# A change to a kernel

A Trainium2 kernel in raw Bass for eight cores. Each change is traced through the code before it is run; then its result is given, and at the end why.

## The inputs

From the reference program:

~~~python
kernel_name = 'mk_seq_postln_d1_jaxref_2048_cf7bdc'
def setup_inputs(seed: int = 0):
    np.random.seed(seed)
    _w = jnp.asarray
    def _L0_attn_setup():
        import jax, jax.numpy as jnp
        import numpy as np
        B, S, D = (2, 2048, 2048)
        H, HD = (16, 128)
        SCALE = 1.0 / np.sqrt(HD)
        key = jax.random.key(seed)
        ks = jax.random.split(key, 5)
        return {'Q_input': jax.random.normal(ks[0], (B, S, D), dtype=jnp.float32), 'Wq': jax.random.normal(ks[1], (D, H * HD), dtype=jnp.float32) * D ** (-0.5), 'Wk': jax.random.normal(ks[2], (D, HD), dtype=jnp.float32) * D ** (-0.5), 'Wv': jax.random.normal(ks[3], (D, HD), dtype=jnp.float32) * D ** (-0.5), 'Wo': jax.random.normal(ks[4], (H * HD, D), dtype=jnp.float32) * (H * HD) ** (-0.5)}
    _L0_attn_in = _L0_attn_setup()
    def _L0_ffn_setup():
        import jax, jax.numpy as jnp
        import numpy as np
        DIM_IN = 2048
        DIM_HIDDEN = 8192
        key = jax.random.key(seed)
        k_x, k_g, k_u, k_d = jax.random.split(key, 4)
        s_in = 1.0 / np.sqrt(DIM_IN)
        s_hid = 1.0 / np.sqrt(DIM_HIDDEN)
        x = jax.random.normal(k_x, (4, 2048, DIM_IN), dtype=jnp.float32)
        w_gate = jax.random.uniform(k_g, (DIM_HIDDEN, DIM_IN), jnp.float32, -s_in, s_in)
        w_up = jax.random.uniform(k_u, (DIM_HIDDEN, DIM_IN), jnp.float32, -s_in, s_in)
        w_down = jax.random.uniform(k_d, (DIM_IN, DIM_HIDDEN), jnp.float32, -s_hid, s_hid)
        return {'x': x, 'w_gate': w_gate, 'w_up': w_up, 'w_down': w_down}
    _L0_ffn_in = _L0_ffn_setup()
    _d = {
        "L0_attn_Q_input": _L0_attn_in["Q_input"],
        "L0_attn_Wq": _L0_attn_in["Wq"],
        "L0_attn_Wk": _L0_attn_in["Wk"],
        "L0_attn_Wv": _L0_attn_in["Wv"],
        "L0_attn_Wo": _L0_attn_in["Wo"],
        "L0_ffn_w_gate": _L0_ffn_in["w_gate"],
        "L0_ffn_w_up": _L0_ffn_in["w_up"],
        "L0_ffn_w_down": _L0_ffn_in["w_down"],
    }
    _x0 = _d["L0_attn_Q_input"]
    _d["L0_attn_Q_input"] = jax.random.normal(jax.random.fold_in(jax.random.key(seed), 1), (4, 4096, 2048), dtype=_x0.dtype)
    del _x0
    return _d
~~~

## The kernel

This version passes the check below.

~~~python
import numpy as np
import concourse.bass as bass
import concourse.mybir as mybir
from contextlib import ExitStack
F32 = mybir.dt.float32
BF16 = mybir.dt.bfloat16
I32 = mybir.dt.int32
AF = mybir.ActivationFunctionType
ALU = mybir.AluOpType
AP = bass.AP
D = 2048
T = 2048
KT = 16
H = 16
NB = 4
NPAIR = 1024
PSLOT = 10
VW = 130
Q3_AT = 5
RING = 4
NUNIT = 96
SCALE = float(1.0 / np.sqrt(128.0))
EPS = 1e-5
MAGIC = 1597463007.0
CHUNKS = [0, 1, 4, 2, 5, 3, 6, 7]
SEM_NAMES = [
    "d_hn0", "d_hn1", "d_ht", "d_hl", "d_wk", "d_wv",
    "d_wq0", "d_wq1", "d_wq2", "d_wq3", "d_wq4", "d_wq5", "d_wq6", "d_wq7",
    "d_wq8", "d_wq9", "d_wq10", "d_wq11", "d_wq12", "d_wq13", "d_wq14", "d_wq15",
    "d_xa0", "d_xa1", "d_xa2", "d_xa3",
    "d_xt00", "d_xt01", "d_xt10", "d_xt11", "d_xt20", "d_xt21",
    "d_x0", "d_x1", "d_x2", "d_x3", "d_y1f0", "d_y1f1", "d_y1f2", "d_y1f3", "d_y1b",
    "d_y1T0", "d_y1T1", "d_y1T2", "d_y1T3",
    "d_w0", "d_w1", "d_w2", "d_w3",
    "d_r20", "d_r21", "d_r22", "d_r23", "d_r24", "d_r25", "d_r26", "d_r27",
    "d_out0", "d_out1", "d_out2", "d_out3", "d_out4", "d_out5", "d_out6", "d_out7",
    "d_outl",
    "s_init", "s_k", "s_kf", "s_v", "s_vn", "s_q", "s_qf",
    "s_st", "s_exp", "s_pv", "s_rcp", "s_hn",
    "s_wo", "s_r1v", "s_bn", "s_ag", "s_nw", "s_sd1", "s_rr1", "s_nm1", "s_y1", "s_y1b",
    "s_gate", "s_up", "s_silu", "s_gated", "s_du", "s_down", "s_r2v",
    "s_bn2", "s_ag2", "s_sd", "s_rr", "s_rst2", "s_y2", "s_y2d",
]
def wo_slot(gp):
    gg, o = divmod(gp - 267, 16)
    if gg < 0 or o == 15:
        return gg, ()
    return gg, (0, 1) if o == 0 else (o + 1,)
def q_slot(gp):
    f, o = divmod(gp - 8, 16)
    if f < 0 or f > 15 or o == 15:
        return f, ()
    return f, (0, 1) if o == 0 else (o + 1,)
def last_pairs(gp):
    idx, p = divmod(gp, 16)
    if idx == 0 or p < 2:
        return (gp - 2,) if gp >= 2 else ()
    if p < Q3_AT:
        return ()
    k = 2 * (p - Q3_AT)
    if k > p - 2:
        return (gp - 2,)
    return tuple(idx * 16 + c for c in (k, k + 1) if c <= p - 2)
def build():
    nc = bass.Bass("TRN2", target_bir_lowering=False)
    xt_h = nc.dram_tensor("xt_h", [8 * 128, KT * 512], F32, kind="ExternalInput")
    xn_h = nc.dram_tensor("xn_h", [T, D], F32, kind="ExternalInput")
    wkv_h = nc.dram_tensor("wkv_h", [128, KT * 256], F32, kind="ExternalInput")
    wq_h = nc.dram_tensor("wq_h", [16 * 128, KT * 128], F32, kind="ExternalInput")
    wo_h = nc.dram_tensor("wo_h", [16 * 128, D], F32, kind="ExternalInput")
    wf_h = nc.dram_tensor("wf_h", [NUNIT * 128, 4096], F32, kind="ExternalInput")
    ho_hbm = nc.dram_tensor("ho_hbm", [64 * 512, 128], BF16, kind="Internal")
    y1f_hbm = nc.dram_tensor("y1f_hbm", [T, D], F32, kind="Internal")
    y1b_hbm = nc.dram_tensor("y1b_hbm", [T, D], BF16, kind="Internal")
    y_h = nc.dram_tensor("y_h", [T, D], F32, kind="ExternalOutput")
    with ExitStack() as ctx:
        E = ctx.enter_context
        QHY = E(nc.sbuf_tensor("QHY", [128, 32768], BF16))
        WB = E(nc.sbuf_tensor("WB", [128, 32768], BF16))
        KV = E(nc.sbuf_tensor("KV", [128, 4096 + 32 * VW], BF16))
        PX = E(nc.sbuf_tensor("PX", [128, 28672], BF16))
        SR = E(nc.sbuf_tensor("SR", [128, 512], F32))
        RC = E(nc.sbuf_tensor("RC", [128, 512], F32))
        RCP = E(nc.sbuf_tensor("RCP", [128, 8], F32))
        BN1 = E(nc.sbuf_tensor("BN1", [128, 24], F32))
        MV1 = E(nc.sbuf_tensor("MV1", [128, 2], F32))
        BN2 = E(nc.sbuf_tensor("BN2", [128, 192], F32))
        MV2 = E(nc.sbuf_tensor("MV2", [128, 16], F32))
        RS1 = E(nc.sbuf_tensor("RS1", [128, 1], F32))
        RS2 = E(nc.sbuf_tensor("RS2", [128, 8], F32))
        SD2 = E(nc.sbuf_tensor("SD2", [128, 8], F32))
        EPT = E(nc.sbuf_tensor("EPT", [128, 1], F32))
        SD1 = E(nc.sbuf_tensor("SD1", [128, 1], F32))
        NM1 = E(nc.sbuf_tensor("NM1", [128, 1], F32))
        NM2 = E(nc.sbuf_tensor("NM2", [128, 8], F32))
        NVE = E(nc.sbuf_tensor("NVE", [128, 8], F32))
        NTI = E(nc.sbuf_tensor("NTI", [128, 8], I32))
        NTT = E(nc.sbuf_tensor("NTT", [128, 8], F32))
        stA = E(nc.psum_tensor("stA", [128, 1024], F32))
        stB = E(nc.psum_tensor("stB", [128, 1024], F32))
        ho0 = E(nc.psum_tensor("ho0", [128, 512], F32))
        ho1 = E(nc.psum_tensor("ho1", [128, 512], F32))
        hoC = E(nc.psum_tensor("hoC", [128, 512], F32))
        wop = E(nc.psum_tensor("wop", [128, 512], F32))
        S = {n: E(nc.semaphore(n)) for n in SEM_NAMES}
        PXf = PX[:, :].bitcast(F32)
        WBf = WB[:, :].bitcast(F32)
        st2 = (stA, stB)
        ho2 = (ho0, ho1)
        bank = (stA[:, 0:512], stA[:, 512:1024], stB[:, 0:512], stB[:, 512:1024],
                ho0[:, :], ho1[:, :], hoC[:, :], wop[:, :])
        hn = (SR[:, :].bitcast(BF16)[:, 0:512], RC[:, :].bitcast(BF16)[:, 0:512])
        silub = (SR[:, :], RC[:, :])
        def xc(slot, i):
            return PX[:, slot * 8192 + i * 512: slot * 8192 + (i + 1) * 512]
        def wkv(i, v):
            return PX[:, 24576 + v * 2048 + i * 128: 24576 + v * 2048 + (i + 1) * 128]
        def wq(f, i):
            return WB[:, f * 2048 + i * 128: f * 2048 + (i + 1) * 128]
        def wo(f, a, b):
            return WB[:, f * 2048 + a: f * 2048 + b]
        def qhy(f, a, b):
            return QHY[:, f * 2048 + a: f * 2048 + b]
        def kt_ap(t):
            return KV[:, t * 128:(t + 1) * 128]
        def vn_ap(t):
            return KV[:, 4096 + t * VW: 4096 + t * VW + 129]
        def pt_ap(gp, sub, qt):
            a = (gp % PSLOT) * 1024 + sub * 512 + qt * 128
            return PX[:, a:a + 128]
        def r1(row, a, b):
            o = 5120 + (row % 4) * 2048
            return PXf[:, o + a:o + b]
        Y1B = PX[:, 26624:28672]
        def unit(n, a, b):
            o = (n % RING) * 4096
            return PX[:, o + a:o + b]
        def gated(j, a, b):
            if j < 8:
                return KV[:, j * 1024 + a: j * 1024 + b]
            return PX[:, 18432 + (j - 8) * 1024 + a: 18432 + (j - 8) * 1024 + b]
        def r2(tt, a, b):
            return WBf[:, tt * 2048 + a: tt * 2048 + b]
        block = E(nc.Block())
        @block.gpsimd
        def _(e):
            e.dma_start(PX[:, 24576:26624], wkv_h[:, 0:2048]).then_inc(S["d_wk"], 16)
            for qr in range(4):
                e.dma_start(PX[:, qr * 2048:(qr + 1) * 2048],
                            xt_h[0:128, qr * 2048:(qr + 1) * 2048]
                            ).then_inc(S["d_xa%d" % qr], 16)
            e.dma_start(PX[:, 26624:28672], wkv_h[:, 2048:4096]).then_inc(S["d_wv"], 16)
            for f in range(16):
                e.dma_start(WB[:, f * 2048:(f + 1) * 2048],
                            wq_h[f * 128:(f + 1) * 128, :]).then_inc(S["d_wq%d" % f], 16)
            for ci, c in enumerate(CHUNKS):
                slot = ci % 3
                if ci == 0:
                    continue
                if ci >= 3:
                    if CHUNKS[ci - 3] < 3:
                        e.wait_ge(S["s_q"], 16 * (CHUNKS[ci - 3] + 1))
                    else:
                        e.wait_ge(S["s_v"], ci - 2)
                for hf in range(2):
                    e.dma_start(PX[:, slot * 8192 + hf * 4096: slot * 8192 + (hf + 1) * 4096],
                                xt_h[c * 128:(c + 1) * 128, hf * 4096:(hf + 1) * 4096]
                                ).then_inc(S["d_xt%d%d" % (slot, hf)], 16)
            for idx in range(64):
                e.wait_ge(S["s_hn"], 2 * (idx + 1))
                e.dma_start(AP(ho_hbm, idx * 65536, [[128, 128], [16384, 4], [1, 128]]),
                            hn[idx % 2].rearrange("p (a b) -> p a b", a=4)
                            ).then_inc(S["d_hn%d" % (idx % 2)], 16)
                if idx < 16:
                    e.wait_ge(S["s_q"], 48 + idx + 1)
                    e.dma_start(WB[:, idx * 2048:(idx + 1) * 2048],
                                wo_h[idx * 128:(idx + 1) * 128, :]
                                ).then_inc(S["d_wq%d" % idx], 16)
            for n in range(2 * NUNIT):
                if n == 0:
                    e.wait_ge(S["s_pv"], NPAIR)
                    e.wait_ge(S["d_hl"], 64)
                if n == 2:
                    e.wait_ge(S["d_y1f0"], 64)
                if n == 3:
                    e.wait_ge(S["d_y1f1"], 64)
                if n >= RING:
                    qq, r = divmod(n - RING, 24)
                    if r < 16:
                        e.wait_ge(S["s_up"], (qq * 16 + r + 1) * 2)
                    elif r % 2 == 0:
                        e.wait_ge(S["s_du"], qq * 4 + (r - 16) // 2 + 1)
                    else:
                        e.wait_ge(S["s_down"], (qq * 4 + (r - 16) // 2 + 1) * 8)
                u = n % NUNIT
                e.dma_start(unit(n, 0, 4096), wf_h[u * 128:(u + 1) * 128, :]
                            ).then_inc(S["d_w%d" % (n % RING)], 16)
        @block.sync
        def _(e):
            def turn_heads(lo, hi):
                for idx in range(lo, hi):
                    b, h = divmod(idx, 16)
                    e.wait_ge(S["d_hn%d" % (idx % 2)], 16 * (idx // 2 + 1))
                    e.dma_start(qhy(h, b * 512, (b + 1) * 512),
                                ho_hbm[idx * 512:(idx + 1) * 512, :],
                                transpose=True).then_inc(S["d_ht" if h < 15 else "d_hl"], 16)
            turn_heads(0, 16)
            e.wait_ge(S["s_q"], 64)
            for row in range(4):
                e.dma_start(r1(row, 0, 2048), xn_h[row * 128:(row + 1) * 128, :]
                            ).then_inc(S["d_x%d" % row], 16)
            for row in range(16):
                if row == 0:
                    turn_heads(16, 21)
                elif row < 11:
                    turn_heads(17 + 4 * row, 21 + 4 * row)
                elif row == 11:
                    turn_heads(61, 64)
                e.wait_ge(S["s_y1"], row + 1)
                e.dma_start(y1f_hbm[row * 128:(row + 1) * 128, :], r1(row, 0, 2048)
                            ).then_inc(S["d_y1f%d" % (row % 4)], 16)
                e.wait_ge(S["s_y1b"], row + 1)
                e.dma_start(y1b_hbm[row * 128:(row + 1) * 128, :], Y1B
                            ).then_inc(S["d_y1b"], 16)
                if 1 <= row and row + 3 < 16:
                    e.wait_ge(S["d_y1f%d" % ((row - 1) % 4)], 16 * ((row - 1) // 4 + 1))
                    e.dma_start(r1(row + 3, 0, 2048), xn_h[(row + 3) * 128:(row + 4) * 128, :]
                                ).then_inc(S["d_x%d" % ((row + 3) % 4)], 16)
                if row % 4 == 3:
                    b = row // 4
                    e.wait_ge(S["d_y1b"], 16 * (row + 1))
                    for i in range(KT):
                        e.dma_start(qhy(i, b * 512, (b + 1) * 512),
                                    y1b_hbm[b * 512:(b + 1) * 512, i * 128:(i + 1) * 128],
                                    transpose=True).then_inc(S["d_y1T%d" % b], 16)
            e.wait_ge(S["s_wo"], 48 + 16)
            for k in range(4):
                e.wait_ge(S["d_y1f%d" % k], 64)
            for tt in range(8):
                e.dma_start(r2(tt, 0, 2048), y1f_hbm[tt * 128:(tt + 1) * 128, :]
                            ).then_inc(S["d_r2%d" % tt], 16)
            for tt in range(8):
                e.wait_ge(S["s_y2"], tt + 1)
                e.dma_start(y_h[tt * 128:(tt + 1) * 128, :], r2(tt, 0, 2048)
                            ).then_inc(S["d_out%d" % tt], 16)
            for tt in range(8):
                e.wait_ge(S["d_out%d" % tt], 16)
                e.dma_start(r2(tt, 0, 2048), y1f_hbm[(8 + tt) * 128:(9 + tt) * 128, :]
                            ).then_inc(S["d_r2%d" % tt], 16)
            for tt in range(7):
                e.wait_ge(S["s_y2"], 8 + tt + 1)
                e.dma_start(y_h[(8 + tt) * 128:(9 + tt) * 128, :], r2(tt, 0, 2048)
                            ).then_inc(S["d_out%d" % tt], 16)
            e.wait_ge(S["s_y2d"], 1)
            e.dma_start(y_h[15 * 128:16 * 128, 1024:2048], r2(7, 1024, 2048)
                        ).then_inc(S["d_outl"], 16)
            e.wait_ge(S["s_y2"], 16)
            e.dma_start(y_h[15 * 128:16 * 128, 0:1024], r2(7, 0, 1024)
                        ).then_inc(S["d_out7"], 16)
            for tt in range(8):
                e.wait_ge(S["d_out%d" % tt], 32)
            e.wait_ge(S["d_outl"], 16)
        @block.tensor
        def _(e):
            def qk(gp):
                idx, p = divmod(gp, 16)
                b, h = divmod(idx, 16)
                if gp >= 2:
                    e.wait_ge(S["s_exp"], gp - 1)
                if gp == 768:
                    e.wait_ge(S["s_qf"], 64)
                for sub in range(2):
                    t = 2 * p + sub
                    mm = e.matmul(st2[p % 2][:, sub * 512:(sub + 1) * 512], kt_ap(t),
                                  qhy(h, b * 512, (b + 1) * 512), start=True, stop=True)
                mm.then_inc(S["s_st"], 1)
            e.wait_ge(S["d_wk"], 16)
            for ci, c in enumerate(CHUNKS):
                slot = ci % 3
                if ci >= 1:
                    e.wait_ge(S["s_kf"], ci)
                for i in range(KT):
                    if ci == 0:
                        if i % 4 == 0:
                            e.wait_ge(S["d_xa%d" % (i // 4)], 16)
                    elif i % 8 == 0:
                        e.wait_ge(S["d_xt%d%d" % (slot, i // 8)],
                                  16 * (ci // 3 + (1 if slot else 0)))
                    mm = e.matmul(ho0[:, :], wkv(i, 0), xc(slot, i),
                                  start=(i == 0), stop=(i == KT - 1))
                mm.then_inc(S["s_k"], 1)
                if ci == 7:
                    e.wait_ge(S["s_qf"], 48)
                    for gp in range(2):
                        qk(gp)
                if ci == 0:
                    e.wait_ge(S["d_wv"], 16)
                if ci >= 1:
                    e.wait_ge(S["s_vn"], ci)
                for i in range(KT):
                    for j in range(4):
                        mm = e.matmul(ho1[:, j * 128:(j + 1) * 128],
                                      xc(slot, i)[:, j * 128:(j + 1) * 128], wkv(i, 1),
                                      start=(i == 0 and j == 0), stop=(i == KT - 1),
                                      skip_group_check=True)
                mm.then_inc(S["s_v"], 1)
                if c < 3:
                    for f in range(16):
                        gq = c * 16 + f
                        if c == 0:
                            e.wait_ge(S["d_wq%d" % f], 16)
                        if gq >= 4:
                            e.wait_ge(S["s_qf"], gq - 3)
                        for i in range(KT):
                            mm = e.matmul(bank[gq % 4], wq(f, i), xc(slot, i),
                                          start=(i == 0), stop=(i == KT - 1))
                        mm.then_inc(S["s_q"], 1)
            e.wait_ge(S["s_kf"], 8)
            e.wait_ge(S["s_vn"], 8)
            e.wait_ge(S["s_init"], 1)
            def pv_main(gp):
                idx, p = divmod(gp, 16)
                if p == 0 and idx >= 2:
                    e.wait_ge(S["s_hn"], 2 * (idx - 1))
                for sub in range(2):
                    t = 2 * p + sub
                    for qt in range(3):
                        e.matmul(ho2[idx % 2][:, qt * 129:(qt + 1) * 129],
                                 pt_ap(gp, sub, qt), vn_ap(t),
                                 start=(t == 0 and qt == 0), stop=(t == 31),
                                 skip_group_check=True)
            def pv_last(gp):
                idx, p = divmod(gp, 16)
                if p == 0 and idx >= 1:
                    e.wait_ge(S["s_hn"], 2 * idx)
                for sub in range(2):
                    t = 2 * p + sub
                    mm = e.matmul(hoC[:, 0:129], pt_ap(gp, sub, 3), vn_ap(t),
                                  start=(t == 0), stop=(t == 31))
                mm.then_inc(S["s_pv"], 1)
            def q_mm(f, i):
                if f >= 1 and i == 0:
                    e.wait_ge(S["s_qf"], 48 + f)
                mm = e.matmul(wop[:, :], wq(f, i), xc(2, i),
                              start=(i == 0), stop=(i == KT - 1))
                if i == KT - 1:
                    mm.then_inc(S["s_q"], 1)
            def wo_mm(gg, f):
                row, dc = divmod(gg, 4)
                if gg == 0:
                    e.wait_ge(S["d_wq%d" % f], 32)
                if f == 0:
                    if gg == 0:
                        e.wait_ge(S["s_qf"], 64)
                    if gg % 16 == 0:
                        e.wait_ge(S["d_ht"], 15 * (gg + 16))
                    if gg >= 1:
                        e.wait_ge(S["s_r1v"], gg)
                if f == 15 and gg % 16 == 0:
                    e.wait_ge(S["d_hl"], gg + 16)
                mm = e.matmul(wop[:, :], qhy(f, row * 128, (row + 1) * 128),
                              wo(f, dc * 512, (dc + 1) * 512),
                              start=(f == 0), stop=(f == 15))
                if f == 15:
                    mm.then_inc(S["s_wo"], 1)
            for gp in range(NPAIR):
                idx, p = divmod(gp, 16)
                b, h = divmod(idx, 16)
                if gp >= 2:
                    qk(gp)
                if gp >= 2:
                    pv_main(gp - 2)
                for g3 in last_pairs(gp):
                    pv_last(g3)
                fq, ks = q_slot(gp)
                for i in ks:
                    q_mm(fq, i)
                gg, fs = wo_slot(gp)
                for f in fs:
                    wo_mm(gg, f)
            for gp in (NPAIR - 2, NPAIR - 1):
                e.wait_ge(S["s_exp"], gp + 1)
                pv_main(gp)
                for g3 in last_pairs(gp + 2):
                    pv_last(g3)
            for f in range(6, 16):
                wo_mm(47, f)
            e.wait_ge(S["d_ht"], 16 * 60)
            for qt in range(4):
                for f in range(16):
                    if qt == 0 and f == 15:
                        e.wait_ge(S["d_hl"], 16 * 4)
                    for dc in range(4):
                        bk = (qt % 2) * 4 + dc
                        if f == 0 and qt == 1 and bk == 7:
                            e.wait_ge(S["s_r1v"], 48)
                        if f == 0 and qt >= 2:
                            e.wait_ge(S["s_r1v"], 48 + (qt - 2) * 4 + dc + 1)
                        mm = e.matmul(bank[bk],
                                      qhy(f, 1536 + qt * 128, 1536 + (qt + 1) * 128),
                                      wo(f, dc * 512, (dc + 1) * 512),
                                      start=(f == 0), stop=(f == 15))
                        if f == 15:
                            mm.then_inc(S["s_wo"], 1)
            def down_by_tile(qq):
                n = qq * 24 + 22
                for u in range(2):
                    e.wait_ge(S["d_w%d" % ((n + u) % RING)], 16 * ((n + u) // RING + 1))
                for tt in range(8):
                    e.wait_ge(S["s_r2v"], (qq * 4 + 2) * 8 + tt + 1)
                    for u in range(2):
                        for hh in range(8):
                            mm = e.matmul(bank[tt],
                                          gated(u * 8 + hh, tt * 128, (tt + 1) * 128),
                                          unit(n + u, hh * 512, (hh + 1) * 512),
                                          start=(u == 0 and hh == 0),
                                          stop=(u == 1 and hh == 7))
                        if u == 0 and tt == 7:
                            mm.then_inc(S["s_du"], 1)
                    mm.then_inc(S["s_down"], 1)
            for blk in range(2):
                e.wait_ge(S["d_y1T%d" % (2 * blk)], 256)
                e.wait_ge(S["d_y1T%d" % (2 * blk + 1)], 256)
                for q in range(4):
                    qq = blk * 4 + q
                    for j in range(16):
                        n = qq * 24 + j
                        e.wait_ge(S["d_w%d" % (n % RING)], 16 * (n // RING + 1))
                        for tc in range(2):
                            pi = (qq * 16 + j) * 2 + tc
                            pr = pi % 4
                            if j < 2:
                                if qq == 0:
                                    e.wait_ge(S["s_r1v"], 48 + (12 if pr < 2 else 16))
                                else:
                                    e.wait_ge(S["s_r2v"], (qq - 1) * 32 + 24 + 2 * pr + 2)
                            else:
                                e.wait_ge(S["s_gated"], pi - 3)
                            ta = blk * 1024 + tc * 512
                            for i in range(KT):
                                mm = e.matmul(bank[2 * pr], unit(n, i * 128, (i + 1) * 128),
                                              qhy(i, ta, ta + 512),
                                              start=(i == 0), stop=(i == KT - 1))
                            mm.then_inc(S["s_gate"], 1)
                            for i in range(KT):
                                mm = e.matmul(bank[2 * pr + 1],
                                              unit(n, 2048 + i * 128, 2048 + (i + 1) * 128),
                                              qhy(i, ta, ta + 512),
                                              start=(i == 0), stop=(i == KT - 1))
                            mm.then_inc(S["s_up"], 1)
                    for dc in range(4):
                        if q == 3 and dc == 3:
                            down_by_tile(qq)
                            continue
                        for u in range(2):
                            n = qq * 24 + 16 + dc * 2 + u
                            e.wait_ge(S["d_w%d" % (n % RING)], 16 * (n // RING + 1))
                            if dc == 0:
                                e.wait_ge(S["s_gated"], qq * 32 + 16 * (u + 1))
                            for tt in range(8):
                                if u == 0:
                                    if dc == 0:
                                        e.wait_ge(S["s_gated"], qq * 32 + 28 + tt // 2 + 1)
                                    else:
                                        e.wait_ge(S["s_r2v"], (qq * 4 + dc - 1) * 8 + tt + 1)
                                for hh in range(8):
                                    mm = e.matmul(bank[tt],
                                                  gated(u * 8 + hh, tt * 128, (tt + 1) * 128),
                                                  unit(n, hh * 512, (hh + 1) * 512),
                                                  start=(u == 0 and hh == 0),
                                                  stop=(u == 1 and hh == 7))
                                if u == 1:
                                    mm.then_inc(S["s_down"], 1)
                                elif tt == 7:
                                    mm.then_inc(S["s_du"], 1)
        @block.scalar
        def _(e):
            for gp in range(NPAIR):
                idx, p = divmod(gp, 16)
                e.wait_ge(S["s_st"], gp + 1)
                if gp >= PSLOT:
                    e.wait_ge(S["s_pv"], gp - PSLOT + 1)
                e.activation(PX[:, (gp % PSLOT) * 1024:(gp % PSLOT + 1) * 1024], st2[p % 2][:, :],
                             AF.Exp, scale=SCALE).then_inc(S["s_exp"], 1)
            for qt in range(4):
                row = 12 + qt
                e.wait_ge(S["s_ag"], row + 1)
                e.activation(SD1[:, :], MV1[:, 1:2], AF.Sqrt, bias=EPT[:, :]
                             ).then_inc(S["s_sd1"], 1)
                e.wait_ge(S["s_nm1"], qt + 1)
                e.wait_ge(S["d_y1b"], 16 * row)
                e.activation(Y1B, r1(row, 0, 2048), AF.Identity,
                             scale=RS1[:, :], bias=NM1[:, :]).then_inc(S["s_y1b"], 1)
                e.activation(r1(row, 0, 2048), r1(row, 0, 2048), AF.Identity,
                             scale=RS1[:, :], bias=NM1[:, :]).then_inc(S["s_y1"], 1)
            e.wait_ge(S["d_hn0"], 16 * 32)
            e.wait_ge(S["d_hn1"], 16 * 32)
            for blk in range(2):
                for pl in range(128):
                    pi = blk * 128 + pl
                    e.wait_ge(S["s_gate"], pi + 1)
                    if pi >= 2:
                        e.wait_ge(S["s_gated"], pi - 1)
                    e.activation(silub[pi % 2], bank[2 * (pi % 4)], AF.Silu
                                 ).then_inc(S["s_silu"], 1)
                for tt in range(8):
                    last = blk == 1 and tt == 7
                    e.wait_ge(S["s_ag2"], blk * 8 + tt + 1)
                    e.activation(SD2[:, tt:tt + 1], MV2[:, 2 * tt + 1:2 * tt + 2], AF.Sqrt,
                                 bias=EPT[:, :]).then_inc(S["s_sd"], 1)
                    e.wait_ge(S["s_rst2"], blk * 8 + tt + 1)
                    e.activation(r2(tt, 0, 1024 if last else 2048),
                                 r2(tt, 0, 1024 if last else 2048), AF.Identity,
                                 scale=RS2[:, tt:tt + 1], bias=NM2[:, tt:tt + 1]
                                 ).then_inc(S["s_y2"], 1)
        @block.vector
        def _(e):
            e.memset(AP(KV, 4096 + 128, [[4096 + 32 * VW, 128], [VW, 32]]), 1.0
                     ).then_inc(S["s_init"], 1)
            e.memset(EPT[:, :], EPS).then_inc(S["s_init"], 1)
            nw = [0]
            def newton(var, y, n):
                ve, ti, t = NVE[:, 0:n], NTI[:, 0:n], NTT[:, 0:n]
                e.tensor_scalar(ve, var, EPS, None, ALU.add).then_inc(S["s_nw"], 1)
                nw[0] += 1
                e.wait_ge(S["s_nw"], nw[0])
                e.tensor_scalar(ti, ve.bitcast(I32), 1, None, ALU.logical_shift_right
                                ).then_inc(S["s_nw"], 1)
                nw[0] += 1
                e.wait_ge(S["s_nw"], nw[0])
                e.tensor_scalar(y.bitcast(I32), ti, -1.0, MAGIC, ALU.mult, ALU.add
                                ).then_inc(S["s_nw"], 1)
                nw[0] += 1
                for _ in range(4):
                    e.wait_ge(S["s_nw"], nw[0])
                    e.tensor_tensor(t, y, y, ALU.mult).then_inc(S["s_nw"], 1)
                    nw[0] += 1
                    e.wait_ge(S["s_nw"], nw[0])
                    e.scalar_tensor_tensor(t, t, -0.5, ve, ALU.mult, ALU.mult
                                           ).then_inc(S["s_nw"], 1)
                    nw[0] += 1
                    e.wait_ge(S["s_nw"], nw[0])
                    e.scalar_tensor_tensor(y, t, 1.5, y, ALU.add, ALU.mult
                                           ).then_inc(S["s_nw"], 1)
                    nw[0] += 1
                e.wait_ge(S["s_nw"], nw[0])
            for ci, c in enumerate(CHUNKS):
                e.wait_ge(S["s_k"], ci + 1)
                e.tensor_copy(KV[:, c * 512:(c + 1) * 512], ho0[:, :]).then_inc(S["s_kf"], 1)
                e.wait_ge(S["s_v"], ci + 1)
                e.tensor_copy(AP(KV, 4096 + 4 * c * VW, [[4096 + 32 * VW, 128], [VW, 4], [1, 128]]),
                              AP(ho1, 0, [[512, 128], [128, 4], [1, 128]])
                              ).then_inc(S["s_vn"], 1)
                if c < 3:
                    for f in range(16):
                        gq = c * 16 + f
                        e.wait_ge(S["s_q"], gq + 1)
                        e.tensor_copy(qhy(f, c * 512, (c + 1) * 512), bank[gq % 4]
                                      ).then_inc(S["s_qf"], 1)
            def ln_row(row):
                e.wait_ge(S["s_bn"], 4 * (row + 1))
                if row >= 1:
                    e.wait_ge(S["s_y1"], row)
                e.bn_aggr(MV1[:, :], BN1[:, :]).then_inc(S["s_ag"], 1)
                e.wait_ge(S["s_ag"], row + 1)
                newton(MV1[:, 1:2], RS1[:, :], 1)
                e.tensor_scalar(r1(row, 0, 2048), r1(row, 0, 2048), MV1[:, 0:1], RS1[:, :],
                                ALU.subtract, ALU.mult).then_inc(S["s_y1"], 1)
                if row >= 1:
                    e.wait_ge(S["d_y1b"], 16 * row)
                e.wait_ge(S["s_y1"], row + 1)
                e.tensor_copy(Y1B, r1(row, 0, 2048)).then_inc(S["s_y1b"], 1)
            def wo_evac(gg):
                row, dc = divmod(gg, 4)
                e.wait_ge(S["s_wo"], gg + 1)
                if dc == 0:
                    e.wait_ge(S["d_x%d" % (row % 4)], 16 * (row // 4 + 1))
                a = r1(row, dc * 512, (dc + 1) * 512)
                e.tensor_tensor(a, wop[:, :], a, ALU.add).then_inc(S["s_r1v"], 1)
                e.wait_ge(S["s_r1v"], gg + 1)
                e.bn_stats(BN1[:, dc * 6:(dc + 1) * 6], a).then_inc(S["s_bn"], 1)
                if dc == 3:
                    ln_row(row)
            def ho_norm(idx):
                r0 = 4 * (idx % 2)
                ho = ho2[idx % 2]
                e.wait_ge(S["s_pv"], 16 * (idx + 1))
                e.reciprocal(RCP[:, r0 + 3:r0 + 4], hoC[:, 128:129]).then_inc(S["s_rcp"], 1)
                e.reciprocal(RCP[:, r0:r0 + 3], AP(ho, 128, [[512, 128], [129, 3]])
                             ).then_inc(S["s_rcp"], 1)
                if idx >= 2:
                    e.wait_ge(S["d_hn%d" % (idx % 2)], 16 * (idx // 2))
                e.wait_ge(S["s_rcp"], 2 * idx + 1)
                e.tensor_scalar(hn[idx % 2][:, 384:512], hoC[:, 0:128],
                                RCP[:, r0 + 3:r0 + 4], None, ALU.mult).then_inc(S["s_hn"], 1)
                e.wait_ge(S["s_rcp"], 2 * idx + 2)
                e.tensor_tensor(hn[idx % 2][:, 0:384].rearrange("p (a b) -> p a b", a=3),
                                AP(ho, 0, [[512, 128], [129, 3], [1, 128]]),
                                AP(RCP, r0, [[8, 128], [1, 3], [0, 128]]),
                                ALU.mult).then_inc(S["s_hn"], 1)
            for gp in range(NPAIR):
                idx, p = divmod(gp, 16)
                b, h = divmod(idx, 16)
                if p == 2 and idx >= 1:
                    ho_norm(idx - 1)
                fq, ks = q_slot(gp)
                if ks and ks[-1] == 15:
                    e.wait_ge(S["s_q"], 48 + fq + 1)
                    e.tensor_copy(qhy(fq, 1536, 2048), wop[:, :]).then_inc(S["s_qf"], 1)
                gg, fs = wo_slot(gp)
                if fs and fs[-1] == 15:
                    wo_evac(gg)
            ho_norm(63)
            wo_evac(47)
            for qt in range(4):
                row = 12 + qt
                for dc in range(4):
                    g = qt * 4 + dc
                    e.wait_ge(S["s_wo"], 48 + g + 1)
                    if dc == 0:
                        e.wait_ge(S["d_x%d" % (row % 4)], 16 * (row // 4 + 1))
                    a = r1(row, dc * 512, (dc + 1) * 512)
                    e.tensor_tensor(a, bank[(qt % 2) * 4 + dc], a, ALU.add
                                    ).then_inc(S["s_r1v"], 1)
                    e.wait_ge(S["s_r1v"], 48 + g + 1)
                    e.bn_stats(BN1[:, dc * 6:(dc + 1) * 6], a).then_inc(S["s_bn"], 1)
                e.wait_ge(S["s_bn"], 4 * (row + 1))
                e.wait_ge(S["s_y1"], row)
                e.bn_aggr(MV1[:, :], BN1[:, :]).then_inc(S["s_ag"], 1)
                e.wait_ge(S["s_sd1"], qt + 1)
                e.reciprocal(RS1[:, :], SD1[:, :]).then_inc(S["s_rr1"], 1)
                e.wait_ge(S["s_rr1"], qt + 1)
                e.scalar_tensor_tensor(NM1[:, :], MV1[:, 0:1], -1.0, RS1[:, :],
                                       ALU.mult, ALU.mult).then_inc(S["s_nm1"], 1)
            for blk in range(2):
                for q in range(4):
                    qq = blk * 4 + q
                    if qq >= 1:
                        e.wait_ge(S["s_down"], qq * 32)
                    for j in range(16):
                        for tc in range(2):
                            pi = (qq * 16 + j) * 2 + tc
                            e.wait_ge(S["s_silu"], pi + 1)
                            e.wait_ge(S["s_up"], pi + 1)
                            if pi == 16:
                                for k in range(4):
                                    e.wait_ge(S["d_y1f%d" % k], 64)
                                e.wait_ge(S["s_y1b"], 16)
                            e.tensor_tensor(gated(j, tc * 512, (tc + 1) * 512), silub[pi % 2],
                                            bank[2 * (pi % 4) + 1], ALU.mult
                                            ).then_inc(S["s_gated"], 1)
                    for dc in range(4):
                        for tt in range(8):
                            dn = (qq * 4 + dc) * 8 + tt
                            e.wait_ge(S["s_down"], dn + 1)
                            if q == 0 and dc == 0:
                                e.wait_ge(S["d_r2%d" % tt], 16 * (blk + 1))
                            a = r2(tt, dc * 512, (dc + 1) * 512)
                            e.tensor_tensor(a, bank[tt], a, ALU.add).then_inc(S["s_r2v"], 1)
                            if q == 3:
                                e.wait_ge(S["s_r2v"], dn + 1)
                                o = (tt * 4 + dc) * 6
                                e.bn_stats(BN2[:, o:o + 6], a).then_inc(S["s_bn2"], 1)
                            if q == 3 and dc == 3:
                                e.wait_ge(S["s_bn2"], blk * 32 + 24 + tt + 1)
                                e.bn_aggr(MV2[:, 2 * tt:2 * tt + 2], BN2[:, tt * 24:(tt + 1) * 24]
                                          ).then_inc(S["s_ag2"], 1)
                            if q == 3 and dc == 3:
                                k = blk * 8 + tt + 1
                                e.wait_ge(S["s_sd"], k)
                                e.reciprocal(RS2[:, tt:tt + 1], SD2[:, tt:tt + 1]
                                             ).then_inc(S["s_rr"], 1)
                                e.wait_ge(S["s_rr"], k)
                                e.scalar_tensor_tensor(NM2[:, tt:tt + 1], MV2[:, 2 * tt:2 * tt + 1],
                                                       -1.0, RS2[:, tt:tt + 1], ALU.mult, ALU.mult
                                                       ).then_inc(S["s_rst2"], 1)
            e.wait_ge(S["s_ag2"], 16)
            e.tensor_scalar(r2(7, 1024, 2048), r2(7, 1024, 2048), MV2[:, 14:15], RS2[:, 7:8],
                            ALU.subtract, ALU.mult).then_inc(S["s_y2d"], 1)
    return nc
def tile_pm(w):
    R, C = w.shape
    n = R // 128
    return np.ascontiguousarray(w.reshape(n, 128, C).transpose(1, 0, 2).reshape(128, n * C))
def make_core_inputs(wq, wk, wv, wo, wg, wu, wd):
    out = {}
    kv = np.stack([wk.reshape(KT, 128, 128), wv.reshape(KT, 128, 128)], axis=0)
    out["wkv_h"] = np.ascontiguousarray(kv.transpose(2, 0, 1, 3).reshape(128, KT * 256))
    out["wq_h"] = np.ascontiguousarray(
        wq.reshape(KT, 128, 16, 128).transpose(2, 1, 0, 3).reshape(16 * 128, KT * 128))
    out["wo_h"] = wo
    gu = np.stack([wg.reshape(4, 16, 128, KT, 128), wu.reshape(4, 16, 128, KT, 128)], axis=2)
    gu = gu.transpose(0, 1, 5, 2, 4, 3).reshape(4, 16, 128, 4096)
    dn = wd.reshape(4, 512, 4, 2, 8, 128).transpose(2, 0, 3, 5, 4, 1).reshape(4, 8, 128, 4096)
    out["wf_h"] = np.ascontiguousarray(
        np.concatenate([gu, dn], axis=1).reshape(NUNIT * 128, 4096))
    return out
def make_xt(xb, half):
    other = 1 - half
    xperm = np.concatenate([xb[half * 2048:(half + 1) * 2048],
                            xb[other * 2048:(other + 1) * 2048]], axis=0)
    return np.ascontiguousarray(
        xperm.reshape(8, 512, KT, 128).transpose(0, 3, 2, 1).reshape(8 * 128, KT * 512))
def kernel(L0_attn_Q_input, L0_attn_Wq, L0_attn_Wk, L0_attn_Wv, L0_attn_Wo,
           L0_ffn_w_gate, L0_ffn_w_up, L0_ffn_w_down):
    from concourse.bass_utils import run_bass_kernel_spmd
    x = np.ascontiguousarray(np.asarray(L0_attn_Q_input, dtype=np.float32))
    wq = np.ascontiguousarray(np.asarray(L0_attn_Wq, dtype=np.float32))
    wk = np.ascontiguousarray(np.asarray(L0_attn_Wk, dtype=np.float32))
    wv = np.ascontiguousarray(np.asarray(L0_attn_Wv, dtype=np.float32))
    wo = np.ascontiguousarray(np.asarray(L0_attn_Wo, dtype=np.float32))
    wg = np.ascontiguousarray(np.asarray(L0_ffn_w_gate, dtype=np.float32))
    wu = np.ascontiguousarray(np.asarray(L0_ffn_w_up, dtype=np.float32))
    wd = np.ascontiguousarray(np.asarray(L0_ffn_w_down, dtype=np.float32))
    shared = make_core_inputs(wq, wk, wv, wo, wg, wu, wd)
    in_maps = []
    for core in range(8):
        b, half = core // 2, core % 2
        m = dict(shared)
        m["xt_h"] = make_xt(x[b], half)
        m["xn_h"] = np.ascontiguousarray(x[b, half * 2048:(half + 1) * 2048])
        in_maps.append(m)
    nc = build()
    res = run_bass_kernel_spmd(nc, in_maps, core_ids=list(range(8)))
    out = np.empty((4, 4096, 2048), dtype=np.float32)
    for core in range(8):
        b, half = core // 2, core % 2
        out[b, half * 2048:(half + 1) * 2048] = np.asarray(
            res.results[core]["y_h"], dtype=np.float32)
    return out
~~~

## The check

Each version is built for the chip and then run in the instruction-level simulator with its race detector on. The run must end, and the outputs must be finite and agree with the reference within bounds. A version can fail by a data race, a semaphore race, a deadlock, NaN or inf, wrong values, a read of memory that it has not written, or a refusal by the build. The simulator fills memory that was never written with NaN and refuses most reads of bytes that still belong to an earlier tile.

## Change 1, to the kernel above

~~~diff
--- before.py
+++ after.py
@@ -23,13 +23,16 @@
 EPS = 1e-5
 MAGIC = 1597463007.0
 CHUNKS = [0, 1, 4, 2, 5, 3, 6, 7]
+LOADS = [1, 4, 7, 2, 5, 3, 6]
+SLOT = {0: 0, 1: 1, 4: 2, 2: 0, 5: 1, 3: 2, 6: 0, 7: 3}
+USE = {1: 1, 4: 1, 7: 1, 2: 1, 5: 2, 3: 2, 6: 2}
 SEM_NAMES = [
     "d_hn0", "d_hn1", "d_ht", "d_hl", "d_wk", "d_wv",
     "d_wq0", "d_wq1", "d_wq2", "d_wq3", "d_wq4", "d_wq5", "d_wq6", "d_wq7",
     "d_wq8", "d_wq9", "d_wq10", "d_wq11", "d_wq12", "d_wq13", "d_wq14", "d_wq15",
     "d_xa0", "d_xa1", "d_xa2", "d_xa3",
-    "d_xt00", "d_xt01", "d_xt10", "d_xt11", "d_xt20", "d_xt21",
-    "d_x0", "d_x1", "d_x2", "d_x3", "d_y1f0", "d_y1f1", "d_y1f2", "d_y1f3", "d_y1b",
+    "d_xt00", "d_xt01", "d_xt10", "d_xt11", "d_xt20", "d_xt21", "d_xt30", "d_xt31",
+    "d_x0", "d_x1", "d_x2", "d_x3", "d_y1f0", "d_y1f1", "d_y1f2", "d_y1f3", "d_y1b", "d_yk0", "d_yk1", "d_yk2", "d_yk3",
     "d_y1T0", "d_y1T1", "d_y1T2", "d_y1T3",
     "d_w0", "d_w1", "d_w2", "d_w3",
     "d_r20", "d_r21", "d_r22", "d_r23", "d_r24", "d_r25", "d_r26", "d_r27",
@@ -112,6 +115,8 @@
         hn = (SR[:, :].bitcast(BF16)[:, 0:512], RC[:, :].bitcast(BF16)[:, 0:512])
         silub = (SR[:, :], RC[:, :])
         def xc(slot, i):
+            if slot == 3:
+                return QHY[:, i * 2048 + 1536:(i + 1) * 2048]
             return PX[:, slot * 8192 + i * 512: slot * 8192 + (i + 1) * 512]
         def wkv(i, v):
             return PX[:, 24576 + v * 2048 + i * 128: 24576 + v * 2048 + (i + 1) * 128]
@@ -132,6 +137,8 @@
             o = 5120 + (row % 4) * 2048
             return PXf[:, o + a:o + b]
         Y1B = PX[:, 26624:28672]
+        def y1k(k):
+            return KV[:, k * 2048:(k + 1) * 2048]
         def unit(n, a, b):
             o = (n % RING) * 4096
             return PX[:, o + a:o + b]
@@ -153,19 +160,20 @@
             for f in range(16):
                 e.dma_start(WB[:, f * 2048:(f + 1) * 2048],
                             wq_h[f * 128:(f + 1) * 128, :]).then_inc(S["d_wq%d" % f], 16)
-            for ci, c in enumerate(CHUNKS):
-                slot = ci % 3
-                if ci == 0:
-                    continue
-                if ci >= 3:
-                    if CHUNKS[ci - 3] < 3:
-                        e.wait_ge(S["s_q"], 16 * (CHUNKS[ci - 3] + 1))
+            for c in LOADS:
+                slot = SLOT[c]
+                if c in (2, 5, 6):
+                    e.wait_ge(S["s_q"], {2: 16, 5: 32, 6: 48}[c])
+                if c == 3:
+                    e.wait_ge(S["s_v"], 3)
+                for hf in range(2):
+                    src = xt_h[c * 128:(c + 1) * 128, hf * 4096:(hf + 1) * 4096]
+                    if slot == 3:
+                        dst = AP(QHY, hf * 16384 + 1536, [[32768, 128], [2048, 8], [1, 512]])
+                        src = src.rearrange("p (i n) -> p i n", i=8)
                     else:
-                        e.wait_ge(S["s_v"], ci - 2)
-                for hf in range(2):
-                    e.dma_start(PX[:, slot * 8192 + hf * 4096: slot * 8192 + (hf + 1) * 4096],
-                                xt_h[c * 128:(c + 1) * 128, hf * 4096:(hf + 1) * 4096]
-                                ).then_inc(S["d_xt%d%d" % (slot, hf)], 16)
+                        dst = PX[:, slot * 8192 + hf * 4096: slot * 8192 + (hf + 1) * 4096]
+                    e.dma_start(dst, src).then_inc(S["d_xt%d%d" % (slot, hf)], 16)
             for idx in range(64):
                 e.wait_ge(S["s_hn"], 2 * (idx + 1))
                 e.dma_start(AP(ho_hbm, idx * 65536, [[128, 128], [16384, 4], [1, 128]]),
@@ -209,12 +217,17 @@
             for row in range(4):
                 e.dma_start(r1(row, 0, 2048), xn_h[row * 128:(row + 1) * 128, :]
                             ).then_inc(S["d_x%d" % row], 16)
-            for row in range(16):
+            def turn_rows(b):
+                for i in range(KT):
+                    e.dma_start(qhy(i, b * 512, (b + 1) * 512),
+                                y1b_hbm[b * 512:(b + 1) * 512, i * 128:(i + 1) * 128],
+                                transpose=True).then_inc(S["d_y1T%d" % b], 16)
+            for row in range(12):
                 if row == 0:
                     turn_heads(16, 21)
                 elif row < 11:
                     turn_heads(17 + 4 * row, 21 + 4 * row)
-                elif row == 11:
+                else:
                     turn_heads(61, 64)
                 e.wait_ge(S["s_y1"], row + 1)
                 e.dma_start(y1f_hbm[row * 128:(row + 1) * 128, :], r1(row, 0, 2048)
@@ -222,17 +235,28 @@
                 e.wait_ge(S["s_y1b"], row + 1)
                 e.dma_start(y1b_hbm[row * 128:(row + 1) * 128, :], Y1B
                             ).then_inc(S["d_y1b"], 16)
-                if 1 <= row and row + 3 < 16:
+                if row >= 1:
                     e.wait_ge(S["d_y1f%d" % ((row - 1) % 4)], 16 * ((row - 1) // 4 + 1))
                     e.dma_start(r1(row + 3, 0, 2048), xn_h[(row + 3) * 128:(row + 4) * 128, :]
                                 ).then_inc(S["d_x%d" % ((row + 3) % 4)], 16)
-                if row % 4 == 3:
-                    b = row // 4
+                if row in (3, 7):
                     e.wait_ge(S["d_y1b"], 16 * (row + 1))
-                    for i in range(KT):
-                        e.dma_start(qhy(i, b * 512, (b + 1) * 512),
-                                    y1b_hbm[b * 512:(b + 1) * 512, i * 128:(i + 1) * 128],
-                                    transpose=True).then_inc(S["d_y1T%d" % b], 16)
+                    turn_rows(row // 4)
+            e.wait_ge(S["d_y1f3"], 48)
+            e.dma_start(r1(15, 0, 2048), xn_h[15 * 128:16 * 128, :]).then_inc(S["d_x3"], 16)
+            for k in range(4):
+                row = 12 + k
+                e.wait_ge(S["s_y1b"], row + 1)
+                e.dma_start(y1b_hbm[row * 128:(row + 1) * 128, :], y1k(k)
+                            ).then_inc(S["d_yk%d" % k], 16)
+                e.wait_ge(S["s_y1"], row + 1)
+                e.dma_start(y1f_hbm[row * 128:(row + 1) * 128, :], r1(row, 0, 2048)
+                            ).then_inc(S["d_y1f%d" % k], 16)
+            e.wait_ge(S["d_y1b"], 16 * 12)
+            turn_rows(2)
+            for k in range(4):
+                e.wait_ge(S["d_yk%d" % k], 16)
+            turn_rows(3)
             e.wait_ge(S["s_wo"], 48 + 16)
             for k in range(4):
                 e.wait_ge(S["d_y1f%d" % k], 64)
@@ -267,6 +291,8 @@
                 b, h = divmod(idx, 16)
                 if gp >= 2:
                     e.wait_ge(S["s_exp"], gp - 1)
+                if gp == 14:
+                    e.wait_ge(S["s_kf"], 8)
                 if gp == 768:
                     e.wait_ge(S["s_qf"], 64)
                 for sub in range(2):
@@ -275,35 +301,42 @@
                                   qhy(h, b * 512, (b + 1) * 512), start=True, stop=True)
                 mm.then_inc(S["s_st"], 1)
             e.wait_ge(S["d_wk"], 16)
+            def k_mm(slot, i):
+                mm = e.matmul(ho0[:, :], wkv(i, 0), xc(slot, i),
+                              start=(i == 0), stop=(i == KT - 1))
+                if i == KT - 1:
+                    mm.then_inc(S["s_k"], 1)
+            def v_mm(slot, i):
+                for j in range(4):
+                    mm = e.matmul(ho1[:, j * 128:(j + 1) * 128],
+                                  xc(slot, i)[:, j * 128:(j + 1) * 128], wkv(i, 1),
+                                  start=(i == 0 and j == 0), stop=(i == KT - 1),
+                                  skip_group_check=True)
+                if i == KT - 1:
+                    mm.then_inc(S["s_v"], 1)
             for ci, c in enumerate(CHUNKS):
-                slot = ci % 3
-                if ci >= 1:
-                    e.wait_ge(S["s_kf"], ci)
-                for i in range(KT):
-                    if ci == 0:
+                slot = SLOT[c]
+                if ci == 0:
+                    for i in range(KT):
                         if i % 4 == 0:
                             e.wait_ge(S["d_xa%d" % (i // 4)], 16)
-                    elif i % 8 == 0:
-                        e.wait_ge(S["d_xt%d%d" % (slot, i // 8)],
-                                  16 * (ci // 3 + (1 if slot else 0)))
-                    mm = e.matmul(ho0[:, :], wkv(i, 0), xc(slot, i),
-                                  start=(i == 0), stop=(i == KT - 1))
-                mm.then_inc(S["s_k"], 1)
-                if ci == 7:
-                    e.wait_ge(S["s_qf"], 48)
-                    for gp in range(2):
-                        qk(gp)
-                if ci == 0:
+                        k_mm(slot, i)
                     e.wait_ge(S["d_wv"], 16)
-                if ci >= 1:
+                    for i in range(KT):
+                        v_mm(slot, i)
+                else:
+                    e.wait_ge(S["s_kf"], ci)
                     e.wait_ge(S["s_vn"], ci)
-                for i in range(KT):
-                    for j in range(4):
-                        mm = e.matmul(ho1[:, j * 128:(j + 1) * 128],
-                                      xc(slot, i)[:, j * 128:(j + 1) * 128], wkv(i, 1),
-                                      start=(i == 0 and j == 0), stop=(i == KT - 1),
-                                      skip_group_check=True)
-                mm.then_inc(S["s_v"], 1)
+                    for hf in range(2):
+                        e.wait_ge(S["d_xt%d%d" % (slot, hf)], 16 * USE[c])
+                        if ci == 7 and hf == 1:
+                            e.wait_ge(S["s_qf"], 48)
+                            for gp in range(2):
+                                qk(gp)
+                        for i in range(8 * hf, 8 * hf + 8):
+                            k_mm(slot, i)
+                        for i in range(8 * hf, 8 * hf + 8):
+                            v_mm(slot, i)
                 if c < 3:
                     for f in range(16):
                         gq = c * 16 + f
@@ -315,13 +348,13 @@
                             mm = e.matmul(bank[gq % 4], wq(f, i), xc(slot, i),
                                           start=(i == 0), stop=(i == KT - 1))
                         mm.then_inc(S["s_q"], 1)
-            e.wait_ge(S["s_kf"], 8)
-            e.wait_ge(S["s_vn"], 8)
             e.wait_ge(S["s_init"], 1)
             def pv_main(gp):
                 idx, p = divmod(gp, 16)
                 if p == 0 and idx >= 2:
                     e.wait_ge(S["s_hn"], 2 * (idx - 1))
+                if gp == 14:
+                    e.wait_ge(S["s_vn"], 8)
                 for sub in range(2):
                     t = 2 * p + sub
                     for qt in range(3):
@@ -482,14 +515,14 @@
                     e.wait_ge(S["s_pv"], gp - PSLOT + 1)
                 e.activation(PX[:, (gp % PSLOT) * 1024:(gp % PSLOT + 1) * 1024], st2[p % 2][:, :],
                              AF.Exp, scale=SCALE).then_inc(S["s_exp"], 1)
+            e.wait_ge(S["s_pv"], NPAIR)
             for qt in range(4):
                 row = 12 + qt
                 e.wait_ge(S["s_ag"], row + 1)
                 e.activation(SD1[:, :], MV1[:, 1:2], AF.Sqrt, bias=EPT[:, :]
                              ).then_inc(S["s_sd1"], 1)
                 e.wait_ge(S["s_nm1"], qt + 1)
-                e.wait_ge(S["d_y1b"], 16 * row)
-                e.activation(Y1B, r1(row, 0, 2048), AF.Identity,
+                e.activation(y1k(qt), r1(row, 0, 2048), AF.Identity,
                              scale=RS1[:, :], bias=NM1[:, :]).then_inc(S["s_y1b"], 1)
                 e.activation(r1(row, 0, 2048), r1(row, 0, 2048), AF.Identity,
                              scale=RS1[:, :], bias=NM1[:, :]).then_inc(S["s_y1"], 1)
@@ -642,6 +675,8 @@
                             pi = (qq * 16 + j) * 2 + tc
                             e.wait_ge(S["s_silu"], pi + 1)
                             e.wait_ge(S["s_up"], pi + 1)
+                            if qq == 0 and tc == 0 and j < 8 and j % 2 == 0:
+                                e.wait_ge(S["d_yk%d" % (j // 2)], 16)
                             if pi == 16:
                                 for k in range(4):
                                     e.wait_ge(S["d_y1f%d" % k], 64)
~~~

### Trace

1. The diff in order.
 - Constants: `LOADS`, `SLOT`, `USE` replace `ci % 3`. New semaphores `d_xt30/31` and `d_yk0..3`.
 - `xc`: slot 3 maps to QHY columns `i*2048+1536 .. (i+1)*2048`. `y1k(k)` is KV columns k*2048..(k+1)*2048.
 - gpsimd: loads go in the order 1,4,7,2,5,3,6, and chunk 7 goes to QHY.
 - sync: the row loop stops at 12; rows 12-15 store from `y1k` on `d_yk`; `turn_rows` is factored out.
 - tensor: `qk` gains an `s_kf` 8 wait at gp 14. K and V matmuls alternate by halves. The two qk of chunk 7 move between the halves. `s_kf` 8 and `s_vn` 8 before the attention loop are removed; `pv_main` waits `s_vn` 8 at gp 14.
 - scalar: `s_pv` NPAIR is awaited, Y1B is replaced by `y1k(qt)`, and the `d_y1b` wait is dropped.
 - vector: `d_yk` waits stand before the gated writes.

2. Do the slot reloads have their readers behind them? Chunk 2 into slot 0 waits `s_q` 16, after chunk 0's K, V and q. Chunk 5 into slot 1 waits `s_q` 32, after chunk 1. Chunk 3 into slot 2 waits `s_v` 3, which is chunks 0, 1, 4. Chunk 6 into slot 0 waits `s_q` 48, after chunk 2. `USE` counts match: slot 0 sees chunk 2 (16) then 6 (32), slot 1 sees 1 then 5, slot 2 sees 4 then 3, slot 3 only 7. Each second load is issued only after PE consumed both halves of the first, so no two loads share a semaphore in flight.

3. Chunk 7 in QHY. The destination `AP(QHY, hf*16384+1536, [[32768,128],[2048,8],[1,512]])` covers i = 0..7 or 8..15, columns 1536..2047, within the row. It is read by `xc(3, i)` after `d_xt30/31` reach 16. The next writer is `tensor_copy(qhy(fq,1536,2048), wop)`, first at gp 22 after `s_q` 49. That q matmul follows chunk 7's V on PE, and the Trainium skill's tensor page says matmuls complete in program order. Earlier q evacuations use columns below 1536. The load is issued from gpsimd with a cast, as the DMA page requires. This closes.

4. K and V interleaving: `ho0` and `ho1` are separate tensors of 2 KiB, one bank each. K starts only at i=0, V only at i=0, j=0, so the halves do not clear each other's bits. Their evacuation before reuse is `s_kf >= ci` and `s_vn >= ci`, both at the head of each chunk.

5. Early qk at chunk 7, hf 1: gp 0 and 1 read K tiles 0..3 (chunk 0) and q batch 0, both covered by `s_qf` 48. Their banks stA/stB were last read by those q copies. Exp 0 and 1 write PX 0..2047, slot 0, whose chunk 6 matmuls precede these qk on PE. Later exps reach PX 10239, in slot 1, chunk 5, finished earlier. K tiles up to gp 13 are t=27, chunk 6, covered by `s_kf` 7; t=28 needs chunk 7 and `qk(14)` waits 8. V tiles are covered likewise by `s_vn` 7 and by 8 at `pv_main(14)`. The data operands are sound.

6. The removed block also guarded PSUM banks. Question: who still reads `ho0` when `pv_main(0)` writes it? `ho2[0]` is `ho0`. The vector's chunk 7 line is `e.wait_ge(S["s_k"], 8)` then `e.tensor_copy(KV[:, 3584:4096], ho0[:, :])`, raising `s_kf` to 8. On PE, after chunk 7's last `v_mm`, the lines are `wait s_init 1`, nothing for gp 0 and 1 (c=7 has no q, `last_pairs` is empty, `q_slot` gives none). At gp 2: `qk(2)` waits `s_exp >= 1`, then `pv_main(0)`: `p == 0 and idx >= 2` is false, `gp == 14` is false, so the matmul with start goes into `ho0[:, 0:129]` at once.

7. Does any of these waits carry the vector copy? `s_init` was raised first thing by the vector's memset. `s_exp` 1 comes from ACT's exp(0), which waits only `s_st` 1, from qk(0) inside chunk 7, before `s_k` reached 8. `s_qf` 48 came from chunk 2. `s_kf` 7 and `s_vn` 7 belong to chunk 6. The first wait on 8 is in `qk(14)`, twelve trips later. So the read of `ho0` for chunk 7 and the write by `pv_main(0)` have no ordering between them. In time, the second half's V matmuls (8 x 4 of 128 columns, near 2 µs) lie between `s_k` 8 and the write, and the copy costs under 1 µs, so values would probably survive; that is spacing, not order. The PSUM page says a VectorE read and a TensorE write on one bank and quadrant need a semaphore.

8. `ho1`: first written by `pv_main(16)`, after the `s_vn` 8 wait of `pv_main(14)`. `hoC` is not used by the projection. Only `ho0` is exposed.

9. The tail. ACT writes `y1k(qt)` after `s_pv` 1024, behind all K and V readers on PE; k=3 ends at column 8192 of 8256. Stores wait `s_y1b` row+1. The gated write j=0 covers KV 0..1023 and waits `d_yk0`; j=2 waits `d_yk1`; j=6 waits `d_yk3`. Rows 4..14 load at iterations 1..11, and row 15 after `d_y1f3` 48 (rows 3, 7, 11). `turn_rows(3)` follows the four `d_yk`, so evacuation of all tail Wo matmuls precedes the overwrite of batch 3 columns. `turn_rows(2)` waits 192 for rows 0..11. No cycle: ACT no longer depends on Y1B stores, and sync waits only on ACT and its own DMAs.

10. Weighing: loads, tail and semaphore counts close. The single open place is `ho0` between the chunk 7 K evacuation and `pv_main(0)`, unordered on every schedule because the `s_kf` 8 wait now comes at gp 14. The forecast is that the race detector reports a data race on that PSUM bank.

Verdict before the run: it fails with a data race (chance of passing: 6 in 100).

### Result

The version failed with a data race.

~~~text
PsumBankConflict: PSUM bank conflict (core 0): PE WRITE(ho0) and the earlier DVE READ(ho0) both use PSUM bank 4, partitions 0-31, and nothing orders them: the earlier instruction is DVE instruction #65 and engine PE is only synchronized with DVE instructions through #64.
Prior Instruction I-32328 : DVE TensorCopy out=[dt.bfloat16@KV_set+3584:[[8256, 128], [1, 512]]] in=[dt.float32@ho0_set:[[512, 128], [1, 512]]]  update:S[s_kf]++1
Current Instruction I-2509 :  PE Matmult out=[dt.float32@ho0_set:[[512, 128], [1, 129]]] in=[dt.bfloat16@KV_set+4096:[[8256, 128], [1, 129]], dt.bfloat16@PX_set:[[28672, 128], [1, 128]]] start_tensor_calc=True stop_tensor_calc=False tile_size=(128, 128) tile_position=(0, 0) 
~~~

## Trying a fix

Steps 6 and 7 found it: DVE #65, the `TensorCopy` to `KV+3584` from `ho0` that raises `s_kf` to 8, is unordered against the `[1, 129]` matmul of `pv_main(0)`; PE holds DVE only through #64. The first write of `ho0` has to wait for `s_kf` 8.

~~~diff
--- before.py
+++ after.py
@@ -354,4 +354,6 @@
                 if p == 0 and idx >= 2:
                     e.wait_ge(S["s_hn"], 2 * (idx - 1))
+                if gp == 0:
+                    e.wait_ge(S["s_kf"], 8)
                 if gp == 14:
                     e.wait_ge(S["s_vn"], 8)
~~~

The new wait puts the last K copy out of `ho0` before the first attention write there. The copy needs only `s_k` 8, which PE raised earlier, and it stands before the DVE's wait for `s_v` 8, so no cycle forms. `ho1` is still guarded by `s_vn` 8 at pair 14, ahead of `pv_main(16)`. No count changes. The remaining risk is a fault in the tail, with `y1k` and `d_yk`, which the early stop hid; the recount finds none. Chance of passing: 91 in 100.

The patched version passed the check.

The run confirms that ordering `ho0` removes the reported conflict and that nothing behind it, the tail included, fails the check; the patched version was not run on a chip. The patch cures the fault. It gives up only the freedom of `pv_main(0)` to start before the last K copy, and keeps the rest of the change. The `s_kf` 8 wait in `qk(14)` now comes later on PE and could go.

## Why change 1 failed

The rule comes from the message and the PSUM page of the Trainium skill: a VectorE read and a TensorE write on one bank and quadrant must be semaphore-ordered. Before the change, `e.wait_ge(S["s_kf"], 8)` in front of the attention loop gave that order.

On a chip, the intervening V matmuls probably let the copy finish first, but nothing guarantees it; an overlap would raise `PSUM_COLLISION` and corrupt the read. Not run.

The trace in hindsight. The forecast was right, and so was its cause. Steps 6 and 7 decided it, and both hold.

Step 9's "sync waits only on ACT and its own DMAs" holds for the tail through `turn_rows(3)`; the unchanged wait on `s_wo` 64 behind it is on PE, and the patched version keeps it.

The patched version's pass settles the loads, the tail and `ho1` for the simulator only.

To carry over. When a wait that stood before a loop is moved to the trip where its SBUF data is first needed, check also which PSUM bank it was guarding and on which trip that bank is first rewritten.
